# A change to a kernel

A Trainium2 kernel in Tile. Each change is traced through the code before it is run; then its result is given, and at the end why.

## The inputs

From the reference program:

~~~python
kernel_name = 'mk_pixart_seq_d2_seqx_r4_0e4c78'
~~~

The reference program's inputs, by name, type and shape:

~~~text
x: float32 [4, 512, 256]
cond_1024: float32 [4, 256]
ctx_1024: float32 [4, 64, 256]
mask_BxS2_bf0: bool [4, 64]
L0_xcond_ada_w: float32 [256, 1536]
L0_xcond_ada_b: float32 [1536]
L0_xcond_qkv_w: float32 [256, 768]
L0_xcond_qkv_b: float32 [768]
L0_xcond_sa_proj_w: float32 [256, 256]
L0_xcond_sa_proj_b: float32 [256]
L0_xcond_q_w: float32 [256, 256]
L0_xcond_q_b: float32 [256]
L0_xcond_kv_w: float32 [256, 512]
L0_xcond_kv_b: float32 [512]
L0_xcond_ca_proj_w: float32 [256, 256]
L0_xcond_ca_proj_b: float32 [256]
L0_xcond_fc1_w: float32 [256, 1024]
L0_xcond_fc1_b: float32 [1024]
L0_xcond_fc2_w: float32 [1024, 256]
L0_xcond_fc2_b: float32 [256]
L1_xcond_W_mod: float32 [256, 1536]
L1_xcond_b_mod: float32 [1536]
L1_xcond_W_qkv: float32 [256, 768]
L1_xcond_b_qkv: float32 [768]
L1_xcond_W_proj: float32 [256, 256]
L1_xcond_b_proj: float32 [256]
L1_xcond_W_qc: float32 [256, 256]
L1_xcond_b_qc: float32 [256]
L1_xcond_W_kvc: float32 [256, 512]
L1_xcond_b_kvc: float32 [512]
L1_xcond_W_cproj: float32 [256, 256]
L1_xcond_b_cproj: float32 [256]
L1_xcond_W_mlp1: float32 [256, 1024]
L1_xcond_b_mlp1: float32 [1024]
L1_xcond_W_mlp2: float32 [1024, 256]
L1_xcond_b_mlp2: float32 [256]
~~~

## The kernel

This version passes the check below. Lines that stand in the diff are not repeated here, as marked.

~~~python
from contextlib import ExitStack, nullcontext
import concourse.bass as bass
import concourse.tile as tile
from concourse import mybir
from concourse.masks import make_identity
from concourse._compat import with_exitstack
F32 = mybir.dt.float32
F32R = mybir.dt.float32r
I32 = mybir.dt.int32
AF = mybir.ActivationFunctionType
ALU = mybir.AluOpType
AX = mybir.AxisListType
PSUM = bass.MemoryType.PSUM
B, N, D, S, DF = 4, 512, 256, 64, 1024
NT = N // 128
EPS = 1e-6
SCALE = 0.25
BIG = 1e30
def rowb(ap, n=128):
    return ap.unsqueeze(0).broadcast_to([n, ap.shape[-1]])
def raw(ap):
    return ap.bitcast(F32)
class Stream:
    def __init__(self, gen, ahead=None):
        self.gen, self.used, self.done, self.ahead = gen, 0.0, False, ahead
    def step(self):
        try:
            with self.ahead() if self.ahead else nullcontext():
                self.used += next(self.gen) or 1.0
        except StopIteration:
            self.done = True
def side_by_side(*streams):
    live = [[s, s.used, q, r] for s, q, r in streams if not s.done]
    while live:
        e = min(live, key=lambda e: (e[0].used - e[1]) / (e[2] * e[3]))
        s, start, quota, _ = e
        if s.used - start >= quota - 1e-6:
            live.remove(e)
            continue
        s.step()
        if s.done:
            live.remove(e)
def run(gen):
    for _ in gen:
        pass
@with_exitstack
def tile_pixart2(ctx: ExitStack, tc: tile.TileContext, a: dict, out: bass.AP):
    nc = tc.nc
    pe, dve, act, pool, sp = nc.tensor, nc.vector, nc.scalar, nc.gpsimd, nc.sync
    const = ctx.enter_context(tc.tile_pool(name="const", bufs=1))
    wts = ctx.enter_context(tc.tile_pool(name="wts", bufs=1))
    work = ctx.enter_context(tc.tile_pool(name="work", bufs=2))
    psum = ctx.enter_context(tc.tile_pool(name="psum", bufs=2, space=PSUM))
    dram = ctx.enter_context(tc.tile_pool(name="dram", bufs=2, space=bass.MemoryType.DRAM))
    def bank(name, tag):
        return psum.tile([128, 512], F32, name=name, tag=tag, bufs=2 if tag in ("S", "ST") else 1)
# ... lines 57 to 64 stand in the diff
    condT = const.tile([128, 2, B], F32, name="condT")
    siluT = const.tile([128, 2, B], F32, name="siluT")
    one1 = const.tile([1, 128], F32R, name="one1")
    keep = const.tile([128, B], F32, name="keep")
    pair = const.tile([128, 32], F32, name="pair")
    pool.memset(pair, 0.0)
    for u in range(2):
        pool.memset(pair[64 * u:64 * u + 64, 16 * u:16 * u + 16], 1.0)
    mrow = const.tile([1, B * S], F32R, name="mrow")
    Qs = [const.tile([128, 2, 512], F32R, name=f"Qs{i}") for i in range(NQ)]
    Ks = [const.tile([128, 2, 512], F32R, name=f"Ks{i}") for i in range(NQ)]
    Kd = [dram.tile([128, 2, 2, B * S], F32, name=f"Kd{l}", bufs=1) for l in range(2)]
    Vd = [dram.tile([B, 128, 8, 32], F32, name=f"Vd{l}", bufs=1) for l in range(2)]
    L0 = dict(pre="L0_xcond_", mod="ada_w", modb="ada_b", qkv="qkv_w", qkvb="qkv_b", sp="sa_proj_w", spb="sa_proj_b",
              q="q_w", qb="q_b", kv="kv_w", kvb="kv_b", cp="ca_proj_w", cpb="ca_proj_b",
              f1="fc1_w", f1b="fc1_b", f2="fc2_w", f2b="fc2_b", lnctx=False, mask=True, gelu=AF.Gelu)
    L1 = dict(pre="L1_xcond_", mod="W_mod", modb="b_mod", qkv="W_qkv", qkvb="b_qkv", sp="W_proj", spb="b_proj",
              q="W_qc", qb="b_qc", kv="W_kvc", kvb="b_kvc", cp="W_cproj", cpb="b_cproj",
              f1="W_mlp1", f1b="b_mlp1", f2="W_mlp2", f2b="b_mlp2", lnctx=True, mask=False, gelu=AF.Gelu_apprx_tanh)
    LAY = (L0, L1)
    def inp(l, k):
        return a[LAY[l]["pre"] + LAY[l][k]]
    latest = []
    def split_into(wh, wl, src, ncol, nm, tag):
        nk = wh.shape[1]
        if ncol <= 256:
            pieces = [(slice(c, c + 2), slice(0, ncol)) for c in range(0, nk, 2)]
        else:
            pieces = [(slice(c, c + 1), slice(f, min(ncol, f + 512))) for f in range(0, ncol, 512) for c in range(nk)]
        for i, (cs, fs) in enumerate(pieces):
            shape = [cs.stop - cs.start, fs.stop - fs.start]
            stg = work.tile([128] + shape, F32, name=f"stg{nm}{i}", tag=tag, bufs=TB[tag])
            sp.dma_start(out=stg, in_=src[:, cs, fs])
            dve.tensor_copy(wh[:, cs, fs], stg)
            pool.tensor_tensor(wl[:, cs, fs], stg, raw(wh[:, cs, fs]), ALU.subtract)
            yield
    def load_split(l, key, nk, ncol, tag):
        wh = wts.tile([128, nk, ncol], F32R, name=f"{key}H{l}", tag=f"{key}H")
        wl = wts.tile([128, nk, ncol], F32R, name=f"{key}L{l}", tag=f"{key}L")
        W[l][key] = wh, wl
        yield from split_into(wh, wl, inp(l, key).rearrange("(c p) f -> p c f", p=128), ncol, f"{key}{l}", tag)
    def load_cols(l, key, n):
        t = wts.tile([128, n], F32, name=f"{key}c{l}", tag=f"{key}c")
        sp.dma_start(out=t, in_=inp(l, key).rearrange("(j p) -> p j", p=128))
        return t
    def load_row(l, key, lo, hi):
        t = wts.tile([128, hi - lo], F32, name=f"{key}r{l}", tag=f"{key}r")
        sp.dma_start(out=t, in_=rowb(inp(l, key)[lo:hi]))
        return t
    W = [dict(m={}), dict(m={})]
    def load_qkv(l, tag):
        W[l]["qkvbc"] = load_cols(l, "qkvb", 6)
# ... lines 117 to 123 stand in the diff
        yield from load_split(l, "q", 2, D, tag)
    def load_cp(l, tag):
        W[l]["cpbr"] = load_row(l, "cpb", 0, D)
        yield from load_split(l, "cp", 2, D, tag)
    def load_f1(l, tag):
# ... lines 129 to 135 stand in the diff
        for i, ((lh, ll), (rh, rl)) in enumerate(zip(lhs, rhs)):
            pe.matmul(out=out, lhsT=lh, rhs=rh, start=start and i == 0, stop=False)
            pe.matmul(out=out, lhsT=lh, rhs=rl, start=False, stop=False)
            pe.matmul(out=out, lhsT=ll, rhs=rh, start=False, stop=stop and i == n - 1)
    def tchunks(T, lo, hi):
        return [(T[:, 0, c, lo:hi], T[:, 1, c, lo:hi]) for c in range(2)]
    def wchunks(w, lo, hi):
        return [(w[0][:, c, lo:hi], w[1][:, c, lo:hi]) for c in range(w[0].shape[1])]
    def mod_cols(l, names):
        w = inp(l, "mod").rearrange("(c p) f -> p c f", p=128)
        m = W[l]["m"]
        if "mb" not in m:
            m["mb"] = load_cols(l, "modb", 12)
        mb = m["mb"]
        for name in names:
            i = dict(sh_a=0, s1_a=1, sh_m=3, s1_m=4)[name]
            wt = work.tile([128, 2, 256], F32, name=f"mw{l}{i}", tag="g1", bufs=TB["g1"])
            sp.dma_start(out=wt, in_=w[:, :, i * 256:(i + 1) * 256])
            t = wts.tile([128, 2, B], F32, name=f"{name}{l}", tag=f"{name}{l}")
            ps = bank(f"modp{l}{i}", "h1")
            for j in range(2):
                for c in range(2):
                    pe.matmul(out=ps[:, j * 4:j * 4 + 4], lhsT=wt[:, c, j * 128:(j + 1) * 128], rhs=siluT[:, c, :],
                              start=c == 0, stop=c == 1)
            for j in range(2):
                if name[1] == "1":
                    dve.tensor_scalar(t[:, j, :], ps[:, j * 4:j * 4 + 4], mb[:, 2 * i + j:2 * i + j + 1], 1.0, ALU.add, ALU.add)
                else:
                    dve.tensor_scalar(t[:, j, :], ps[:, j * 4:j * 4 + 4], mb[:, 2 * i + j:2 * i + j + 1], None, ALU.add)
            m[name] = t
# ... lines 166 to 172 stand in the diff
            for c in range(2):
# ... lines 174 to 182 stand in the diff
        st = work.tile([128, n, 6], F32, name=f"st{nm}", tag="st" + tg)
        mv = work.tile([128, n, 2], F32, name=f"mv{nm}", tag="mv" + tg)
        for t in range(n):
            dve.bn_stats(st[:, t, :], xt[:, t, :])
            dve.bn_aggr(mv[:, t, :], st[:, t, :])
        ve = work.tile([128, n], F32, name=f"ve{nm}", tag="ve" + tg)
        pool.tensor_scalar(ve, mv[:, :, 1], EPS, None, ALU.add)
        rs = work.tile([128, n], F32, name=f"rs{nm}", tag="rs" + tg)
        pool.tensor_tensor(rs, ve, mhalf[:, 0:n], ALU.pow)
        for t in range(n):
            dve.tensor_scalar(out[:, t, :], xt[:, t, :], mv[:, t, 0:1], rs[:, t:t + 1], ALU.subtract, ALU.mult)
    def turn2(ps, rows):
        for c in range(2):
            for t in range(2):
                pe.transpose(ps[:, c * 256 + t * 128:c * 256 + (t + 1) * 128], rows[:, t, c * 128:(c + 1) * 128], ident)
        return ps.rearrange("p (c n) -> p c n", c=2)
    def parts(H, L, y, lo=pool):
        dve.tensor_copy(H, y)
        lo.tensor_tensor(L, y, raw(H), ALU.subtract)
    def modulated(T, at, pt, b, sh, s1, nm, tag, lo=pool):
        y = work.tile([128, 2, 256], F32, name=f"y{nm}", tag=tag, bufs=TB[tag])
        for c in range(2):
            act.activation(y[:, c, :], pt[:, c, :], AF.Identity, bias=sh[:, c, b:b + 1], scale=s1[:, c, b:b + 1])
# ... lines 206 to 212 stand in the diff
            return bank(name, tags[nb[0] % len(tags)])
        l, b, nm = job.l, job.b, f"a{job.n}"
        m = W[l]["m"]
        w, bc = W[l]["qkv"], W[l]["qkvbc"]
        T = work.tile([128, 2, 2, 512], F32R, name=f"T{nm}", tag="T", bufs=1)
        for hf in range(2):
            xn = work.tile([128, 2, D], F32, name=f"xn{nm}{hf}", tag="xp", bufs=TB["xp"])
            ln_rows(xn, x[b][:, 2 * hf:2 * hf + 2, :], 2, f"{nm}{hf}", "p")
            yield 1
            pt = turn2(pbank(f"lnp{nm}{hf}"), xn)
            modulated(T, hf * 256, pt, b, m["sh_a"], m["s1_a"], f"{nm}{hf}", "xp", lo)
            yield 1
        job.qd = dram.tile([256, 3, 512], F32R, name=f"qd{job.n}", tag="qd", bufs=4)
        job.kd = dram.tile([256, 3, 512], F32R, name=f"kd{job.n}", tag="kd", bufs=4)
        Tc = tchunks(T, 0, 512)
        for j in range(2):
            for k, dst in ((0, job.qd), (2, job.kd)):
                un = f"{'qk'[k // 2]}{nm}{j}"
                ps = pbank(f"pr{un}")
                prods(ps, wchunks(w, (k + j) * 128, (k + j + 1) * 128), Tc)
                y = work.tile([128, 512], F32, name=f"y{un}", tag="xp", bufs=TB["xp"])
                act.activation(y, ps, AF.Identity, bias=bc[:, k + j:k + j + 1])
                cmp = work.tile([128, 2, 512], F32R, name=f"cmp{un}", tag="cmp", bufs=NC)
                parts(cmp[:, 0, :], cmp[:, 1, :], y, lo)
                put_rows(dst, cmp, j, k == 0)
                yield 6
        for t2 in range(2):
            ps = pbank(f"vp{nm}{t2}")
            for i in range(2):
                t = 2 * t2 + i
                prods(ps[:, i * 256:(i + 1) * 256], tchunks(T, t * 128, (t + 1) * 128), wchunks(w, 512, 768))
            for i in range(2):
                if 1 < job.n < B:
                    v = work.tile([128, 16, 17], F32, name=f"V{nm}{2 * t2 + i}", tag="xp", bufs=TB["xp"])
                else:
                    v = work.tile([128, 16, 17], F32, name=f"V{nm}{2 * t2 + i}", tag="V", bufs=8)
                pool.memset(v[:, :, 16:17], 1.0)
                r = lambda ap: ap.rearrange("p (h d) -> p h d", d=16)
                dve.tensor_tensor(v[:, :, 0:16], r(ps[:, i * 256:(i + 1) * 256]), r(W[l]["bv"]), ALU.add)
                if 1 < job.n < B:
                    vd = dram.tile([128, 16 * 17], F32, name=f"Vs{nm}{2 * t2 + i}", bufs=1)
                    sp.dma_start(out=vd, in_=v.rearrange("p h d -> p (h d)"))
                    v = vd
                job.V.append(v)
            yield 6
    def put_rows(dst, cmp, j, is_q):
        d = dst[128 * j:128 * j + 128]
        if is_q:
            sp.dma_start(out=raw(d[:, 0:2, :]), in_=raw(cmp))
            sp.dma_start(out=raw(d[:, 2, :]), in_=raw(cmp[:, 0, :]))
        else:
            sp.dma_start(out=raw(d[:, 0:2, :]), in_=raw(cmp[:, 0, :]).unsqueeze(1).broadcast_to([128, 2, 512]))
            sp.dma_start(out=raw(d[:, 2, :]), in_=raw(cmp[:, 1, :]))
    def stack(job, qd):
        n = (4 * job.n + qd) % NQ
        for dst, src in ((Qs[n], job.qd), (Ks[n], job.kd)):
            v = src.rearrange("(q i p r) g n -> q p (r g) i n", q=4, i=2, p=2)
            for par in range(2):
                ins = sp.dma_start(out=raw(dst[64 * par:64 * par + 48, :, :]), in_=raw(v[qd, par])).ins
        latest[:] = [ins]
        job.QK[qd] = (Qs[n], Ks[n])
    def self_pass1(job, qd):
        nm = f"s{job.n}_{qd}"
        Q, K = job.QK[qd]
        mx = work.tile([128, 16], F32, name=f"mx{nm}", tag="mx")
        for i in range(2):
            for qt in range(4):
                for par in range(2):
                    r = 64 * par
                    s = bank(f"S{nm}{i}{par}{qt}", "S")
                    pe.matmul(out=s, lhsT=Q[r:r + 62, i, qt * 128:(qt + 1) * 128], rhs=K[r:r + 62, i, :], start=True, stop=True)
                    k = par * 8 + i * 4 + qt
                    dve.tensor_reduce(mx[:, k:k + 1], s, AX.X, ALU.max, negate=True)
                    yield 1
        mhl = work.tile([128, 2, 2, 8], F32R, name=f"mhl{nm}", tag="mhl")
        mp = mx.rearrange("p (r k) -> p r k", r=2)
        dve.tensor_copy(mhl[:, :, 0, :], mp)
        dve.tensor_tensor(mhl[:, :, 1, :], mp, raw(mhl[:, :, 0, :]), ALU.subtract)
        pm = bank(f"pm{nm}", "S")
        pe.transpose(pm[0:32, 0:128], raw(mhl).rearrange("p r u k -> p (r u k)"), ident)
        mr = work.tile([32, 128], F32R, name=f"mr{nm}", tag="mr", bufs=1)
        act.copy(mr, pm[0:32, 0:128])
        for par in range(2):
            r = 64 * par + 62
            ins = sp.dma_start(out=raw(Q[r:r + 2, :, :]), in_=raw(mr[16 * par:16 * par + 16, :])).ins
        latest[:] = [ins]
        yield 1
    def self_pass2(job, qd):
        nm = f"t{job.n}_{qd}"
        Q, K = job.QK[qd]
        for kt in range(4):
            P = []
            for g in range(4):
                i, par = g // 2, g % 2
                r = 64 * par
                st = bank(f"ST{nm}{kt}{g}", "ST")
                pe.matmul(out=st, lhsT=K[r:r + 64, i, kt * 128:(kt + 1) * 128], rhs=Q[r:r + 64, i, :], start=True, stop=True)
                p = work.tile([128, 512], F32, name=f"P{nm}{kt}{g}", tag="P", bufs=NP)
                e = act.activation(p, st, AF.Exp, scale=SCALE).ins
                P.append(p)
                yield 1
            for g in range(4):
                mm = pe.matmul(out=pv[32 * g:32 * g + 17, :], lhsT=job.V[kt][:, 4 * qd + g, :], rhs=P[g], start=kt == 0, stop=kt == 3).ins
                if g == 0:
                    tc.add_manual_dep(mm, e.name, mybir.DependencyInfo(mybir.DependencyClass.Sync, mybir.DependencyReason.DATA),
                                      reason="side by side")
            yield 4
        oraw = work.tile([128, 512], F32, name=f"or{nm}", tag="oraw", bufs=1)
        act.copy(oraw, pv)
        pt = bank(f"op{nm}", "ST")
        for qt in range(4):
            pe.transpose(pt[:, qt * 128:(qt + 1) * 128], oraw[:, qt * 128:(qt + 1) * 128], ident)
        rl = work.tile([128, 4, 4, 1], F32, name=f"rl{nm}", tag="rl")
        lv = pt.rearrange("p (t g c) -> p t g c", t=4, g=4)
        dve.reciprocal(rl, lv[:, :, :, 16:17])
        ov = job.otok.rearrange("p t (q g d) -> p t q g d", q=4, g=4)
# ... lines 329 to 450 stand in the diff
                yield 2
            if i >= 1:
                turn(units[i - 1])
                yield 1
# ... lines 455 to 477 stand in the diff
            for i in range(2):
# ... lines 479 to 502 stand in the diff
        kt = work.tile([128, 2, 2, 512], F32R, name=f"kvT{l}", tag="G", bufs=1)
# ... lines 504 to 510 stand in the diff
        cv = a["ctx_1024"].rearrange("(i b) s d -> i b s d", b=2)
        for i in range(2):
            for bb in range(2):
# ... lines 514 to 520 stand in the diff
            pd = pt[:, c, :].rearrange("p (b s) -> p b s", b=B)
            for u in range(2):
                act.copy(Td[:, 0, c, :, u, :], pd)
                dve.tensor_tensor(Td[:, 1, c, :, u, :], pd, raw(Td[:, 0, c, :, u, :]), ALU.subtract)
        yield
        tk = [(Td[:, 0, c, :, 0, :], Td[:, 1, c, :, 0, :]) for c in range(2)]
        for j in range(2):
            ps = bank(f"kcp{nm}{j}", "h0")[:, 0:256]
            prods(ps, wchunks(kvw, j * 128, (j + 1) * 128), tk)
            y = work.tile([128, 2, 256], F32, name=f"kcy{nm}{j}", tag="g0", bufs=TB["g0"])
            act.activation(y[:, 0, :], ps, AF.Identity, bias=kvbc[:, j:j + 1])
            kc = work.tile([128, 2, 256], F32R, name=f"kcs{nm}{j}", tag="kc", bufs=1)
            parts(kc[:, 0, :], kc[:, 1, :], y[:, 0, :])
            sp.dma_start(out=Kd[l][:, j], in_=raw(kc))
            yield
        for b in range(B):
            ps = bank(f"vcp{nm}{b}", "h0")
            prods(ps[:, 0:256], [(T[:, 0, c, b * 128:(b + 1) * 128], T[:, 1, c, b * 128:(b + 1) * 128]) for c in range(2)],
                  wchunks(kvw, 256, 512))
            vt = work.tile([128, 8, 32], F32, name=f"vt{nm}{b}", tag="Vc", bufs=1)
            pool.memset(vt, 0.0)
            r = lambda ap: ap.rearrange("p (i u d) -> p i u d", u=2, d=16)
            for u in range(2):
                us = slice(64 * u, 64 * u + 64)
                dve.tensor_tensor(vt[us, :, 16 * u:16 * u + 16], r(ps[us, 0:256])[:, :, u, :], r(bvc[us])[:, :, u, :], ALU.add)
            sp.dma_start(out=Vd[l][b], in_=vt)
            yield
    sp.dma_start(out=x[0], in_=a["x"][0].rearrange("(t p) d -> p t d", p=128))
    for c in range(2):
        sp.dma_start(out=condT[:, c, :], in_=a["cond_1024"][:, c * 128:(c + 1) * 128].rearrange("b p -> p b"))
    act.activation(siluT, condT, AF.Silu)
# ... lines 552 to 558 stand in the diff
    for t, e in zip(Qs + Ks, [dve, dve, pool] * 2):
        e.memset(raw(t), 0.0)
    dve.memset(pv, 0.0)
# ... lines 562 to 568 stand in the diff
    mc = const.tile([128, B], I32, name="mc")
# ... lines 570 to 582 stand in the diff
            sp.dma_start(out=x[b], in_=a["x"][b].rearrange("(t p) d -> p t d", p=128))
            yield
        yield from mod_rows(0)
        yield from load_sp(0, "g1")
        yield from cross_prep(0)
        yield from load_q(0, "g1")
        yield from load_cp(0, "g1")
        yield from mod_cols(0, ("sh_m", "s1_m"))
        yield from load_f1(0, "g1")
        yield from load_f2(0, "g1")
# ... lines 593 to 609 stand in the diff
            beside.append((Stream(prepare(), None), QZ))
        if n == 0:
            early = (c for k in range(1, B) for c in pre(jobs[k], PTAGS))
            beside.append((Stream(early, lead(PP, n)), QE))
        elif n + 1 < B:
            for t in range(4):
                v = work.tile([128, 16, 17], F32, name=f"V{n + 1}_{t}", tag="V", bufs=8)
                sp.dma_start(out=v.rearrange("p h d -> p (h d)"), in_=jobs[n + 1].V[t])
                jobs[n + 1].V[t] = v
        elif n + 1 < NJ:
# ... lines 620 to 648 stand in the diff
def kernel(**inputs):
    import numpy as _np
    import concourse.bacc as _bacc
    import concourse.tile as _tile
    from concourse import mybir as _mybir
    from concourse.bass_utils import run_bass_kernel_spmd as _run
    nc = _bacc.Bacc("TRN2", target_bir_lowering=False, num_devices=1)
    arrays, args = {}, {}
    for name, v in inputs.items():
        v = _np.ascontiguousarray(v)
        if v.dtype.kind == "b":
            wide = _np.zeros(v.shape + (4,), _np.uint8)
            wide[..., 0] = v.view(_np.uint8)
            v = wide.view(_np.int32)[..., 0]
        arrays[f"in_{name}_dram"] = v
        args[name] = nc.dram_tensor(f"in_{name}_dram", v.shape, _mybir.dt.from_np(v.dtype), kind="ExternalInput").ap()
    outs = []
    for i, (shape, dtype) in enumerate(_OUTS):
        dt = _mybir.dt.from_np(_np.dtype(dtype))
        outs.append(nc.dram_tensor(f"out_{i}_dram", shape, dt, kind="ExternalOutput").ap())
    with _tile.TileContext(nc, schedule_with_timeline_sim=True) as tc:
        tile_pixart2(tc, args, outs[0])
    r = _run(nc, [arrays], core_ids=[0])
    return r.results[0]["out_0_dram"]
~~~

## The check

Each version is built for the chip and then run in the instruction-level simulator with its race detector on. The run must end, and the outputs must be finite and agree with the reference within bounds. A version can fail by a data race, a semaphore race, a deadlock, NaN or inf, wrong values, a read of memory that it has not written, or a refusal by the build. The simulator fills memory that was never written with NaN and refuses most reads of bytes that still belong to an earlier tile. Tile gives a tile its slot at its first write; tiles of one tag take their slots in the order in which the code first writes them, while other ready work may be reordered; a deadlock over slots is found when the kernel is built.

## Change 1, to the kernel above

~~~diff
--- before.py
+++ after.py
@@ -57,8 +57,7 @@
     pv = bank("pv", "pv")
     ident = const.tile([128, 128], F32, name="ident")
     make_identity(nc, ident)
-    blk = const.tile([128, 8], F32, name="blk")
-    dve.tensor_reduce(blk, ident.rearrange("p (h r) -> p h r", h=8), AX.X, ALU.add)
+    Kb = const.tile([128, 2, 2, 512], F32R, name="Kb")
     mhalf = const.tile([128, 4], F32, name="mhalf")
     pool.memset(mhalf, -0.5)
     x = [const.tile([128, NT, D], F32, name=f"x{b}") for b in range(B)]
@@ -117,7 +116,6 @@
         W[l]["bv"] = load_row(l, "qkvb", 512, 768)
         yield from load_split(l, "qkv", 2, 768, tag)
     def load_sp(l, tag):
-        W[l]["spbr"] = load_row(l, "spb", 0, D)
         yield from load_split(l, "sp", 2, D, tag)
     def load_q(l, tag):
         W[l]["qbc"] = load_cols(l, "qb", 2)
@@ -129,7 +127,6 @@
         W[l]["f1bc"] = load_cols(l, "f1b", 8)
         yield from load_split(l, "f1", 2, DF, tag)
     def load_f2(l, tag):
-        W[l]["f2br"] = load_row(l, "f2b", 0, D)
         yield from load_split(l, "f2", 8, D, tag)
     def prods(out, lhs, rhs, start=True, stop=True):
         n = len(lhs)
@@ -166,7 +163,7 @@
             yield
     def mod_rows(l):
         w = inp(l, "mod").rearrange("(c p) f -> p c f", p=128)
-        for name, i in (("g_a", 2), ("g_m", 5)):
+        for name, i, bias in (("g_a", 2, "spb"), ("g_m", 5, "f2b")):
             wt = work.tile([128, 2, 256], F32, name=f"mw{l}{i}", tag="g1", bufs=TB["g1"])
             sp.dma_start(out=wt, in_=w[:, :, i * 256:(i + 1) * 256])
             ps = bank(f"modp{l}{i}", "h1")
@@ -174,9 +171,11 @@
                 pe.matmul(out=ps[0:B, 0:256], lhsT=siluT[:, c, :], rhs=wt[:, c, :], start=c == 0, stop=c == 1)
             bt = work.tile([B, 2, 256], F32, name=f"mgb{l}{i}", tag="g1", bufs=TB["g1"])
             sp.dma_start(out=bt[:, 0, :], in_=rowb(inp(l, "modb")[i * 256:(i + 1) * 256], B))
-            dve.tensor_tensor(bt[:, 1, :], ps[0:B, 0:256], bt[:, 0, :], ALU.add)
-            gd = dram.tile([B, 256], F32, name=f"{name}d{l}", tag=f"{name}d{l}", bufs=1)
-            sp.dma_start(out=gd, in_=bt[:, 1, :])
+            sp.dma_start(out=bt[:, 1, :], in_=rowb(inp(l, bias), B))
+            dve.tensor_tensor(bt[:, 0, :], ps[0:B, 0:256], bt[:, 0, :], ALU.add)
+            dve.tensor_tensor(bt[:, 1, :], bt[:, 0, :], bt[:, 1, :], ALU.mult)
+            gd = dram.tile([B, 512], F32, name=f"{name}d{l}", tag=f"{name}d{l}", bufs=1)
+            sp.dma_start(out=gd, in_=bt.rearrange("b u d -> b (u d)"))
             W[l]["m"][name] = gd
             yield
     def ln_rows(out, xt, n, nm, tg):
@@ -206,7 +205,7 @@
         parts(T[:, 0, :, at:at + 256], T[:, 1, :, at:at + 256], y, lo)
     class Job:
         pass
-    def pre(job, tags=("mq",), lo=pool):
+    def pre(job, tags=("h0",), lo=pool):
         nb = [0]
         def pbank(name):
             nb[0] += 1
@@ -329,122 +328,134 @@
         dve.tensor_tensor(ov[:, :, qd], lv[:, :, :, 0:16], rl.broadcast_to([128, 4, 4, 16]), ALU.mult)
         yield 1
     def gate_row(l, name, b, nm):
-        g = work.tile([128, D], F32, name=f"{name}{nm}", tag=name, bufs=1)
-        sp.dma_start(out=g, in_=W[l]["m"][name][b:b + 1, :].broadcast_to([128, D]))
+        g = work.tile([128, 2, D], F32, name=f"{name}{nm}", tag=name, bufs=1)
+        sp.dma_start(out=g.rearrange("p u d -> p (u d)"), in_=W[l]["m"][name][b:b + 1, :].broadcast_to([128, 2 * D]))
         return g
     def cross_keys(job):
         l, b, nm = job.l, job.b, f"x{job.n}"
-        kc = work.tile([128, 2, 2, 1, S], F32, name=f"kc{nm}", tag="kc", bufs=1)
-        sp.dma_start(out=kc[:, :, :, 0, :], in_=Kd[l][:, :, :, b * S:(b + 1) * S])
+        for g in range(8):
+            rows = slice(16 * g, 16 * g + 16)
+            sp.dma_start(out=raw(Kb[rows, :, :, S * g:S * (g + 1)]), in_=Kd[l][rows, :, :, b * S:(b + 1) * S])
         job.Vc = work.tile([128, 8, 32], F32, name=f"Vc{nm}", tag="Vc", bufs=1)
         sp.dma_start(out=job.Vc, in_=Vd[l][b])
-        job.Kb = work.tile([128, 2, 2, 512], F32R, name=f"Kb{nm}", tag="Kb", bufs=1)
-        for j in range(2):
-            for h in range(2):
-                pool.tensor_tensor(job.Kb[:, j, h].rearrange("p (g k) -> p g k", g=8), kc[:, j, h].broadcast_to([128, 8, S]),
-                                   blk.unsqueeze(2).broadcast_to([128, 8, S]), ALU.mult)
-    def post(job, hf, tags):
-        l, b, nm = job.l, job.b, f"p{job.n}_{hf}_"
-        w, m = W[l], W[l]["m"]
-        sx = x[b][:, 2 * hf:2 * hf + 2, :]
-        g, nb = f"g{hf}", [0]
-        def hbank(name):
-            nb[0] += 1
-            return bank(name, tags[nb[0] % len(tags)])
-        def new_T(un):
-            return work.tile([128, 2, 2, 256], F32R, name=f"T{un}{nm}", tag=f"T{hf}", bufs=1)
-        def tmp(un, shape=(2, 256)):
-            return work.tile([128] + list(shape), F32, name=f"{un}{nm}", tag=g, bufs=TB[g])
-        def next_weights(load):
-            if l == 0 and b == B - 1:
+    class Half:
+        def __init__(self, job, hf, lane, nm):
+            self.tags, self.g, self.tT, self.bT, self.tO = lane
+            self.job, self.hf, self.nm, self.nb = job, hf, f"{nm}{job.n}_{hf}_", 0
+            self.sx = x[job.b][:, 2 * hf:2 * hf + 2, :]
+        def bank(self, name):
+            self.nb += 1
+            return bank(f"{name}{self.nm}", self.tags[self.nb % len(self.tags)])
+        def T(self, un):
+            return work.tile([128, 2, 2, 256], F32R, name=f"T{un}{self.nm}", tag=self.tT, bufs=self.bT)
+        def tmp(self, un, shape=(2, 256)):
+            return work.tile([128] + list(shape), F32, name=f"{un}{self.nm}", tag=self.g, bufs=TB[self.g])
+        def next_weights(self, load):
+            job = self.job
+            if job.l == 0 and job.b == B - 1:
                 job.used[load] = job.used.get(load, 0) + 1
                 if job.used[load] == 2:
-                    run(load(1, g))
-        def rows_T(rows, un):
-            T = new_T(un)
-            pt = turn2(hbank(f"tp{un}{nm}"), rows)
+                    run(load(1, self.g))
+        def rows_T(self, rows, un):
+            T = self.T(un)
+            pt = turn2(self.bank(f"tp{un}"), rows)
             act.copy(T[:, 0], pt)
             dve.tensor_tensor(T[:, 1], pt, raw(T[:, 0]), ALU.subtract)
             return T
-        def project(T, wk, un):
-            ps = hbank(f"{un}{nm}")
+        def project(self, T, wk, un):
+            ps = self.bank(un)
             for i in range(2):
                 prods(ps[:, i * 256:(i + 1) * 256], tchunks(T, i * 128, (i + 1) * 128), wchunks(wk, 0, D))
             return ps.rearrange("p (t d) -> p t d", t=2)
-        def add_gated(ps, bias, gate, un):
-            t = tmp(f"gt{un}")
-            dve.tensor_tensor(t, ps, bias.unsqueeze(1).broadcast_to([128, 2, D]), ALU.add)
-            pool.tensor_tensor(t, t, gate.unsqueeze(1).broadcast_to([128, 2, D]), ALU.mult)
-            pool.tensor_tensor(sx, sx, t, ALU.add)
+        def gate(self, name):
+            g = gate_row(self.job.l, name, self.job.b, self.nm)
+            pool.tensor_tensor(self.sx, self.sx, g[:, 1:2, :].broadcast_to([128, 2, D]), ALU.add)
+            return g[:, 0:1, :].broadcast_to([128, 2, D])
+        def add_gated(self, ps, gate, un):
+            t = self.tmp(f"gt{un}")
+            dve.tensor_tensor(t, ps, gate, ALU.mult)
+            for i in range(2):
+                fast(self.job).tensor_tensor(self.sx[:, i, :], self.sx[:, i, :], t[:, i, :], ALU.add)
+    def fast(job):
+        return dve if job.n == NJ - 1 else pool
+    def stage_a(job, hf, lane, laneq):
+        o, oq = Half(job, hf, lane, "p"), Half(job, hf, laneq, "p")
+        l, b, nm, w, sx = job.l, job.b, o.nm, W[job.l], o.sx
+        gate = o.gate("g_a")
+        T = o.rows_T(job.otok[:, 2 * hf:2 * hf + 2, :], "o")
+        yield 1
+        o.add_gated(o.project(T, w["sp"], "sp"), gate, "a")
+        yield 3
+        o.next_weights(load_sp)
         if hf == 0:
-            job.g_a = gate_row(l, "g_a", b, nm)
             cross_keys(job)
-        T = rows_T(job.otok[:, 2 * hf:2 * hf + 2, :], "o")
-        yield 1
-        add_gated(project(T, w["sp"], "sp"), w["spbr"], job.g_a, "a")
-        yield 3
-        next_weights(load_sp)
-        xn = tmp("xc")
-        ln_rows(xn, sx, 2, f"c{nm}", g)
-        yield 1
-        T = rows_T(xn, "c")
+        xn = o.tmp("xc")
+        ln_rows(xn, sx, 2, f"c{nm}", o.g)
+        yield 1
+        T = o.rows_T(xn, "c")
         pool.tensor_tensor(sx, sx, w["cpbr"].unsqueeze(1).broadcast_to([128, 2, D]), ALU.add)
         yield 1
-        ps = hbank(f"qc{nm}").rearrange("p (j n) -> p j n", j=2)
-        y = tmp("yq")
+        ps = o.bank("qc").rearrange("p (j n) -> p j n", j=2)
+        y = o.tmp("yq")
         for j in range(2):
             prods(ps[:, j, :], wchunks(w["q"], j * 128, (j + 1) * 128), tchunks(T, 0, 256))
         for j in range(2):
             act.activation(y[:, j, :], ps[:, j, :], AF.Identity, bias=w["qbc"][:, j:j + 1])
-        Q = work.tile([128, 2, 2, 256], F32R, name=f"Q{nm}", tag=f"T{hf}", bufs=1)
-        parts(Q[:, 0], Q[:, 1], y)
+        job.Q[hf] = Q = oq.T("q")
+        parts(Q[:, 0], Q[:, 1], y, fast(job))
         yield 3
-        next_weights(load_q)
-        oT = work.tile([128, 2, 256], F32, name=f"oT{nm}", tag=f"oT{hf}", bufs=1)
+        o.next_weights(load_q)
+        job.done["a", hf] = True
+    def stage_b(job, hf, lane):
+        while ("a", hf) not in job.done:
+            lanes["a"].step()
+        o = Half(job, hf, lane, "p")
+        l, b, nm, w, sx, Q = job.l, job.b, o.nm, W[job.l], o.sx, job.Q[hf]
+        oT = work.tile([128, 2, 256], F32, name=f"oT{nm}", tag=o.tO, bufs=1)
         units = [(qt, j) for qt in range(2) for j in range(2)]
         E, Pt = {}, {}
         def scores(u):
             qt, j = u
             un = f"{nm}{qt}{j}"
-            s = hbank(f"cS{un}")
+            s = o.bank(f"cS{qt}{j}")
             qh, ql = (Q[:, h, j, qt * 128:(qt + 1) * 128] for h in range(2))
             masked = LAY[l]["mask"]
             sv = s.rearrange("p (h k) -> p h k", h=8)
-            pe.matmul(out=s, lhsT=qh, rhs=job.Kb[:, j, 0], start=True, stop=False)
-            pe.matmul(out=s, lhsT=qh, rhs=job.Kb[:, j, 1], start=False, stop=False)
-            pe.matmul(out=s, lhsT=ql, rhs=job.Kb[:, j, 0], start=False, stop=not masked)
+            pe.matmul(out=s, lhsT=qh, rhs=Kb[:, j, 0], start=True, stop=False)
+            pe.matmul(out=s, lhsT=qh, rhs=Kb[:, j, 1], start=False, stop=False)
+            pe.matmul(out=s, lhsT=ql, rhs=Kb[:, j, 0], start=False, stop=not masked)
             if masked:
                 pe.matmul(out=sv, lhsT=one1, rhs=mrow[:, b * S:(b + 1) * S].unsqueeze(1).broadcast_to([1, 8, S]),
                           start=False, stop=True)
-            mx = work.tile([128, 8], F32, name=f"mxx{un}", tag="mx" + g)
+            mx = work.tile([128, 8], F32, name=f"mxx{un}", tag="mx" + o.g)
             dve.tensor_reduce(mx, sv, AX.X, ALU.max)
-            e = tmp(f"E{un}", (8, S))
+            e = o.tmp(f"E{qt}{j}", (8, S))
             dve.tensor_tensor(e, sv, mx.unsqueeze(2).broadcast_to([128, 8, S]), ALU.subtract)
             act.activation(e, e, AF.Exp, scale=SCALE)
             E[u] = e
         def turn(u):
             un = f"{nm}{u[0]}{u[1]}"
             ef = E.pop(u).rearrange("p h k -> p (h k)")
-            pt = hbank(f"cT{un}")
+            pt = o.bank(f"cT{u[0]}{u[1]}")
             for i in range(4):
                 pe.transpose(pt[:, i * 128:(i + 1) * 128], ef[:, i * 128:(i + 1) * 128], ident)
-            p = tmp(f"cP{un}", (512,))
+            p = o.tmp(f"cP{u[0]}{u[1]}", (512,))
             if LAY[l]["mask"]:
                 act.mul(p, pt, keep[:, b:b + 1])
             else:
                 act.copy(p, pt)
             Pt[u] = p
         def values(qt):
-            o = hbank(f"cO{nm}{qt}").rearrange("p (v j n) -> p v j n", v=2, j=2)
+            ov = o.bank(f"cO{qt}").rearrange("p (v j n) -> p v j n", v=2, j=2)
             for j in range(2):
                 p = Pt.pop((qt, j))
                 for v in range(2):
                     for i in range(4):
-                        pe.matmul(out=o[32 * i:32 * i + 32, v, j, :], lhsT=pair if v else job.Vc[:, 4 * j + i, :],
+                        pe.matmul(out=ov[32 * i:32 * i + 32, v, j, :], lhsT=pair if v else job.Vc[:, 4 * j + i, :],
                                   rhs=p[:, i * 128:(i + 1) * 128], start=True, stop=True)
             rl = work.tile([128, 2, 128], F32, name=f"rlx{nm}{qt}", tag="rlx", bufs=1)
-            dve.reciprocal(rl, o[:, 1])
-            dve.tensor_tensor(oT[:, :, qt * 128:(qt + 1) * 128], o[:, 0], rl, ALU.mult)
+            dve.reciprocal(rl, ov[:, 1])
+            dve.tensor_tensor(oT[:, :, qt * 128:(qt + 1) * 128], ov[:, 0], rl, ALU.mult)
         for i in range(len(units) + 1):
             if i < len(units):
                 scores(units[i])
@@ -455,23 +466,28 @@
                 if i % 2 == 0:
                     values(units[i - 1][0])
                     yield 2
-        T = new_T("x")
-        parts(T[:, 0], T[:, 1], oT)
-        yield 1
-        dve.tensor_tensor(sx, project(T, w["cp"], "cp"), sx, ALU.add)
+        T = o.T("x")
+        parts(T[:, 0], T[:, 1], oT, fast(job))
+        yield 1
+        dve.tensor_tensor(sx, o.project(T, w["cp"], "cp"), sx, ALU.add)
         yield 3
-        next_weights(load_cp)
-        if hf == 0:
-            job.g_m = gate_row(l, "g_m", b, nm)
-        xn = tmp("xm")
-        ln_rows(xn, sx, 2, f"m{nm}", g)
-        yield 1
-        T = new_T("m")
-        modulated(T, 0, turn2(hbank(f"tpm{nm}"), xn), b, m["sh_m"], m["s1_m"], f"m{nm}", g)
-        yield 1
-        G = work.tile([128, 8, 256], F32, name=f"G{nm}", tag="T" if hf else "G", bufs=1)
+        o.next_weights(load_cp)
+        job.done["b", hf] = True
+    def stage_c(job, hf, lane):
+        while ("b", hf) not in job.done:
+            lanes["b"].step()
+        o = Half(job, hf, lane, "b")
+        l, b, nm, w, m = job.l, job.b, o.nm, W[job.l], W[job.l]["m"]
+        xn = o.tmp("xm")
+        ln_rows(xn, o.sx, 2, f"m{nm}", o.g)
+        gate = o.gate("g_m")
+        yield 1
+        T = o.T("m")
+        modulated(T, 0, turn2(o.bank("tpm"), xn), b, m["sh_m"], m["s1_m"], f"m{nm}", o.g, fast(job))
+        yield 1
+        G = work.tile([128, 8, 256], F32, name=f"G{nm}", tag=o.tO, bufs=1)
         for f2 in range(4):
-            ps = hbank(f"f1{nm}{f2}")
+            ps = o.bank(f"f1{f2}")
             for i in range(2):
                 f = 2 * f2 + i
                 prods(ps[:, i * 256:(i + 1) * 256], wchunks(w["f1"], f * 128, (f + 1) * 128), tchunks(T, 0, 256))
@@ -479,24 +495,24 @@
                 f = 2 * f2 + i
                 act.activation(G[:, f, :], ps[:, i * 256:(i + 1) * 256], AF.Identity, bias=w["f1bc"][:, f:f + 1])
             yield 3
-        next_weights(load_f1)
+        o.next_weights(load_f1)
         act.activation(G, G, LAY[l]["gelu"])
-        ps = hbank(f"f2{nm}")
+        ps = o.bank("f2")
         for f2 in range(4):
             fs = slice(2 * f2, 2 * f2 + 2)
-            H = work.tile([128, 2, 256], F32R, name=f"H{nm}{f2}", tag=f"H{hf}", bufs=HB)
-            L = work.tile([128, 2, 256], F32R, name=f"L{nm}{f2}", tag=f"L{hf}", bufs=HB)
-            parts(H, L, G[:, fs, :], dve if f2 in FD else pool)
+            H = work.tile([128, 2, 256], F32R, name=f"H{nm}{f2}", tag="H", bufs=HB)
+            L = work.tile([128, 2, 256], F32R, name=f"L{nm}{f2}", tag="L", bufs=HB)
+            parts(H, L, G[:, fs, :], dve if f2 in FD else fast(job))
             for i in range(2):
                 prods(ps[:, i * 256:(i + 1) * 256],
                       [(H[:, u, i * 128:(i + 1) * 128], L[:, u, i * 128:(i + 1) * 128]) for u in range(2)],
                       [(w["f2"][0][:, 2 * f2 + u, :], w["f2"][1][:, 2 * f2 + u, :]) for u in range(2)],
                       start=f2 == 0 and i == 0, stop=f2 == 3 and i == 1)
             yield 3
-        add_gated(ps.rearrange("p (t d) -> p t d", t=2), w["f2br"], job.g_m, "m")
+        o.add_gated(ps.rearrange("p (t d) -> p t d", t=2), gate, "m")
         if l == 1:
-            sp.dma_start(out=out[b].rearrange("(t p) d -> p t d", p=128)[:, 2 * hf:2 * hf + 2, :], in_=sx)
-        next_weights(load_f2)
+            sp.dma_start(out=out[b].rearrange("(t p) d -> p t d", p=128)[:, 2 * hf:2 * hf + 2, :], in_=o.sx)
+        o.next_weights(load_f2)
         yield 1
     def cross_prep(l):
         nm = f"k{l}"
@@ -504,7 +520,7 @@
         kvw = (kt[:, 0], kt[:, 1])
         yield from split_into(kt[:, 0], kt[:, 1], inp(l, "kv").rearrange("(c p) f -> p c f", p=128), 512, f"kv{l}", "g0")
         kvbc = load_cols(l, "kvb", 4)
-        bvc = work.tile([128, D], F32, name=f"bvc{l}", tag="oT0", bufs=1)
+        bvc = work.tile([128, D], F32, name=f"bvc{l}", tag="oT", bufs=1)
         sp.dma_start(out=bvc, in_=rowb(inp(l, "kvb")[256:512]))
         yield
         ct = work.tile([128, 2, D], F32, name=f"ctx{l}", tag="g0", bufs=TB["g0"])
@@ -514,7 +530,7 @@
                 sp.dma_start(out=ct[64 * bb:64 * bb + 64, i, :], in_=cv[i, bb])
         if LAY[l]["lnctx"]:
             ln_rows(ct, ct, 2, nm, "g0")
-        T = work.tile([128, 2, 2, 512], F32R, name=f"T{nm}", tag="Kb", bufs=1)
+        T = Kb
         Td = T.rearrange("p h c (b u s) -> p h c b u s", b=B, u=2)
         pt = turn2(bank(f"ctp{nm}", "h0"), ct)
         for c in range(2):
@@ -552,7 +568,7 @@
     run(mod_cols(0, ("sh_a", "s1_a")))
     run(load_qkv(0, "g0"))
     sp.dma_start(out=x[1], in_=a["x"][1].rearrange("(t p) d -> p t d", p=128))
-    ones = work.tile([2, 8, 128], F32R, name="ones", tag="otok", bufs=1)
+    ones = work.tile([2, 8, 128], F32R, name="ones", tag="otok", bufs=2)
     pool.memset(raw(ones), 1.0)
     pool.memset(raw(one1), 1.0)
     o2 = raw(ones).rearrange("p a b -> p (a b)").rearrange("p (i n) -> p i n", i=2)
@@ -562,7 +578,7 @@
     for t in Ks:
         for par in range(2):
             sp.dma_start(out=raw(t[64 * par + 62:64 * par + 64, :, :]), in_=o2)
-    mu = work.tile([1, B * S], I32, name="mu", tag="oT1", bufs=1)
+    mu = work.tile([1, B * S], I32, name="mu", tag="oT", bufs=1)
     msk = a["mask_BxS2_bf0"]
     sp.dma_start(out=mu, in_=msk.rearrange("b s -> (b s)").unsqueeze(0))
     pool.tensor_scalar(mrow, mu, -BIG, None, ALU.mult)
@@ -570,13 +586,12 @@
     for u in range(2):
         sp.dma_start(out=mc[64 * u:64 * u + 64, :], in_=msk.rearrange("b s -> s b"))
     pool.tensor_scalar(keep, mc, -1.0, 1.0, ALU.mult, ALU.add)
-    jobs = []
+    jobs, NJ = [], 2 * B
     for n in range(2 * B):
         j = Job()
         j.n, j.l, j.b = n, n // B, n % B
-        j.V, j.QK, j.used = [], {}, {}
+        j.V, j.QK, j.used, j.Q, j.done = [], {}, {}, {}, {}
         jobs.append(j)
-    NJ = len(jobs)
     NS = 4 * NJ
     def prepare():
         for b in range(2, B):
@@ -593,17 +608,26 @@
         yield from mod_cols(1, ("sh_a", "s1_a", "sh_m", "s1_m"))
         yield from mod_rows(1)
         yield from cross_prep(1)
+        pool.memset(raw(Kb), 0.0)
     def lead(p, n):
         o = p[n] if isinstance(p, (list, tuple)) else p
         return (lambda: tc.high_priority(offset=o)) if o else None
     def quad(s):
         return jobs[s // 4], s % 4
-    run(pre(jobs[0], ["mq", "S", "ST"], dve))
+    run(pre(jobs[0], ["h0", "S", "ST"], dve))
     stack(jobs[0], 0)
     stack(jobs[0], 1)
     first = Stream((c for s in range(NS) for c in self_pass1(*quad(s))), lead(P1, 0))
     while first.used < 17 + AHEAD:
         first.step()
+    halves = [(j, k) for j in jobs for k in range(2)][:-1]
+    lanes = dict(a=Stream(c for j, k in halves for c in stage_a(j, k, LA, LB)),
+                 b=Stream(c for j, k in halves for c in stage_b(j, k, LB)),
+                 c=Stream(c for j, k in halves for c in stage_c(j, k, LC)))
+    def due(n, f):
+        h = 2 * (n - 1)
+        db, dc = (DB, DC) if n < NJ - 1 else (DB + (DB7 - DB) * f, DC + (DC7 - DC) * f)
+        return dict(a=9 * (h + min(2, 2 * f * SA)), b=20 * (h + 2 * f - db), c=27 * (h + 2 * f - dc))
     for n in range(NJ + 1):
         beside = []
         if n == 0:
@@ -620,29 +644,35 @@
             if n + 1 == B:
                 run(load_qkv(1, "xp"))
             beside.append((Stream(pre(jobs[n + 1]), lead(PP, n)), QP))
-        if n >= 1:
-            end = n == NJ
-            beside.append((Stream(post(jobs[n - 1], 0, TAIL[0] if end else ["h0"]), lead(PH, n)), QH))
-            beside.append((Stream(post(jobs[n - 1], 1, TAIL[1] if end else ["h1"]), lead(PH, n)), QH))
         if n == NJ:
-            side_by_side(*[(st, 1e9, 1.0) for st, _ in beside])
+            last = jobs[-1]
+            t = Stream(c for g in (stage_a(last, 1, LA2, LB2), stage_b(last, 1, LB2), stage_c(last, 1, LC2)) for c in g)
+            LA[0][:], LB[0][:], LC[0][:] = TA, TB_, TC
+            side_by_side((t, 1e9, 1.0), *[(st, 1e9, r) for st, r in zip(lanes.values(), RT)])
             break
         job = jobs[n]
-        job.otok = work.tile([128, NT, D], F32, name=f"ot{n}", tag="otok", bufs=1)
+        job.otok = work.tile([128, NT, D], F32, name=f"ot{n}", tag="otok", bufs=2)
         for u in range(4):
             s = 4 * n + u
             steps = [(Stream(self_pass2(job, u), lead(P2, n)), 33.0, 1.0)]
             if s + 2 < NS:
                 stack(*quad(s + 2))
             steps.append((first, 17.0, 1.0))
+            if n >= 1:
+                to = due(n, (u + 1) / 4)
+                steps += [(st, to[k] - st.used, 1.0) for k, st in lanes.items() if to[k] > st.used]
             side_by_side(*steps, *[(st, q / 4 if u < 3 else 1e9, q / 4e9 if u == 3 else 1.0) for st, q in beside])
-TB = dict(g0=3, g1=3, xp=3)
-TAIL = (["h0", "mq", "S"], ["h1", "ST"])
+TB = dict(g0=2, gb=2, g1=2, xp=2)
+LA, LB, LC = (["h0"], "g0", "Ta", 1, None), (["h2"], "gb", "Q", 2, "oT"), (["h1"], "g1", "Tc", 1, "G")
+LA2, LB2, LC2 = (["h0", "ST"], "xp", "cmp", 1, None), (["h0", "ST"], "xp", "Q", 2, "kc"), (["h0", "ST"], "xp", "cmp", 1, "T")
+TA, TB_, TC = ["h0", "S"], ["h2", "S"], ["h1", "S"]
+RT = (1.0, 1.0, 1.0)
+SA, DB, DC, DB7, DC7 = 1.3, 0.6, 1.4, 0.3, 0.8
 NQ, NP, HB, NC = 3, 4, 2, 1
 FD = (1, 3)
 P1, P2, PP, PH = 0, 0, 0, 0
-QP, QH, QE, QZ = 80.0, 50.0, 200.0, 80.0
-PTAGS = ("mq",)
+QP, QE, QZ = 80.0, 200.0, 80.0
+PTAGS = ("h0",)
 AHEAD = 0
 _INS = None
 _OUTS = [((4, 512, 256), "float32")]
~~~

### Trace

1. Hunks in order.
- `blk` goes; const `Kb` [128,2,2,512] F32R arrives.
- `spbr` and `f2br` loads go.
- `mod_rows` writes a [B,512] DRAM row holding gate and gate*bias.
- `pre` defaults to tag "h0".
- `gate_row` yields [128,2,D]. `cross_keys` writes eight diagonal blocks of `Kb` by DMA.
- `post` becomes class `Half` plus `stage_a`, `stage_b`, `stage_c`, with flags in `job.done` and new tags "gb", "Ta", "Q", "Tc", "oT", "G", "H", "L" and bank "h2".
- `cross_prep` uses `Kb` as its T, and `bvc` moves to tag "oT".
- "otok" gets two slots; "mu" moves to "oT".
- `prepare` ends with a memset of `Kb`.
- Three long-lived streams `lanes`, paced by `due`, replace the per-job `post` streams. Constants change.

2. PSUM banks: "pv" 1, "S" 2, "ST" 2, "h0", "h1", "h2" 1 each. 1+2+2+3 = 8, exactly the eight banks the Trainium skill's PSUM page gives. "mq" has no printed user left. This closes.

3. Gate algebra. The old form was x + (ps+bias)*g; the new one is x + g*bias + ps*g. `bt[:, 0, :]` holds g, `bt[:, 1, :]` holds g*bias, and `gate` adds row 1 and returns row 0. The values agree. The DRAM row is [B,512], read as `broadcast_to([128, 2 * D])`, also 512 wide.

4. Are `Kb`'s off-diagonal blocks zero when `scores` reads them? `Td` fills `Kb` in `cross_prep(0)` and `cross_prep(1)`, then `pool.memset(raw(Kb), 0.0)` follows. `cross_keys` writes rows 16g..16g+15, columns 64g..64g+63, the same block diagonal as the old `blk` mask. The last quarter gives beside streams 1e9, so `prepare` drains before the lanes start at n = 1. The condition at its append is `if n == 0:`. On the printed lines this closes.

5. Units per stage. `stage_a`: 1+3+1+1+3 = 9. `stage_b`: cumulative use after its steps is 2, 4, 5, 7, 8, 10, 12, 13, 14, 16, 17, 20. `stage_c`: 1+1+12+12+1 = 27. These match the 9, 20 and 27 in `due`.

6. When is a flag set? `stage_a` ends with `yield 3`, then `o.next_weights(load_q)`, `job.done["a", hf] = True`. After `used` reaches 9 the generator is still parked on that yield. The next `next()` sets the flag, and inside the same call the comprehension enters `stage_a` for the following half and runs to its first yield. `stage_b` ends the same way. So in the lanes setting a flag also issues the first step of the next half, where there is one.

7. What does that first step read? For `stage_a` it is `o.gate("g_a")` and `T = o.rows_T(job.otok[:, 2 * hf:2 * hf + 2, :], "o")`. `turn2` transposes columns 0..127 and 128..255, so all four head quarters are read. Each quarter is written at the end of `self_pass2(job, qd)` by the tensor_tensor into `ov[:, :, qd]`, 64 columns per quarter u.

8. Paces at n = 1, where h = 0. Targets for a: 5.85, 11.7, 17.55, 18. For b: -2, 8, 18, 28. For c (27*(2f-1.4)): -24.3, -10.8, 2.7, 16.2.
- u = 0: a runs 1, 4, 5, 6. b and c are not listed.
- u = 1: a starts at 6 and goes to 9. b's first step finds ("a",0) unset and steps a to 10, entering job 0's second half, whose otok is complete. a stops at 13. b runs 2, 4, 5, 7, 8.
- u = 2: a starts at 13 with quota 4.55, b at 8 with quota 10, c at 0 with quota 2.7, so c is listed for the first time.

9. u = 2 in detail. All keys start at zero and `min` takes the first in the list, so pass2, `first`, a and b take one step each (a to 14, b to 10), then c steps. `stage_c(jobs[0], 0)` opens with `while ("b", hf) not in job.done: lanes["b"].step()`. b runs 12, 13, 14, 16, 17, 20; the flag is still unset, so b is stepped again. That call sets ("b",0) and enters `stage_b(jobs[0], 1)`, which opens with `while ("a", hf) not in job.done: lanes["a"].step()`. a goes 15, 18, and is stepped once more: ("a",1) is set and `stage_a(jobs[1], 0)` starts.

10. Does `jobs[1].otok` hold its data then? n = 1 is the iteration that allocates it. Only u = 0 and u = 1 have finished, so columns 0..127 are written. `self_pass2(jobs[1], 2)` has taken about one of its steps, and the quarter for u = 3 has not been created. The transposes of columns 128..255 are issued before any writer exists in program order. Tile tracks dependencies in the order written, so the later writes merely wait behind this read. Nothing holds the read back.

11. What lies in those bytes? "otok" has two slots: `ones` takes one, `ot0` the other, `ot1` the one `ones` held. `ones` touched only partitions 0 and 1, so elsewhere columns 128..255 of token tiles 0 and 1 were never written. The transpose reads unwritten bytes or bytes of the earlier tile.

12. Could another schedule avoid it? The issue order comes from Python counters, with no hardware timing in them. If c had not forced it, b would have crossed into half 1 at u = 3 and met a parked at 18, with quarter 3 still missing.

13. `Vc` and `Kb` rewritten too early? At n = 2, u = 0, a starts at 19 with quota 4.85 and b at 28 with quota 10. a at 22 has key 0.62; b at 34 has 0.6, so b goes to 36 (`values(1)`) before `cross_keys(jobs[1])`. The margin is narrow, but the order holds, and no slot cycle appears there.

14. Weighing. Banks, gate algebra, zero blocks and the first `Vc` handover close. The early `rows_T` on `jobs[1].otok` is certain on every schedule and is no slot cycle, so the build should finish. The forecast is a read of bytes that `ot1` has not written.

Verdict before the run: it reads memory that it has not written, or goes out of bounds (chance of passing: 4 in 100).

### Result

The version deadlocked.

~~~text
DeadlockException: Deadlock detected!
Tile qbc1_6830 (needed by I-6831, InstDMACopy from kernel.py::107) is waiting for a slot of tag 'qbc' of pool 'wts' (bufs=1); all of that tag's slots are held by qbc0_771.
Tile cpbr1_7555 (needed by I-7556, InstDMACopy from kernel.py::111) is waiting for a slot of tag 'cpbr' of pool 'wts' (bufs=1); all of that tag's slots are held by cpbr0_790.
Tile f1bc1_7964 (needed by I-7965, InstDMACopy from kernel.py::107) is waiting for a slot of tag 'f1bc' of pool 'wts' (bufs=1); all of that tag's slots are held by f1bc0_904.
Tile g_mb0_1__3244 (needed by I-3245, InstDMACopy from kernel.py::332) is waiting for a slot of tag 'g_m' of pool 'work' (bufs=1); all of that tag's slots are held by g_mb0_0__2465.
Tile Vcx1_3128 (needed by I-3129, InstDMACopy from kernel.py::340) is waiting for a slot of tag 'Vc' of pool 'work' (bufs=1); all of that tag's slots are held by Vcx0_1977.
Tile cT01p0_0__2267 (needed by I-2268, InstMatmult from kernel.py::441) is waiting for a slot of tag 'h2' of pool 'psum' (bufs=1); all of that tag's slots are held by cS10p0_0__2208.
Tile E10p0_0__2215 (needed by I-2216, InstTensorTensor from kernel.py::433) is waiting for a slot of tag 'gb' of pool 'work' (bufs=2); all of that tag's slots are held by E01p0_0__2144, cP00p0_0__2184.
Tile g_ap2_0__3866 (needed by I-3867, InstDMACopy from kernel.py::332) is waiting for a slot of tag 'g_a' of pool 'work' (bufs=1); all of that tag's slots are held by g_ap1_1__3209.
Tile gtap1_1__3336 (needed by I-3337, InstTensorTensor from kernel.py::376) is waiting for a slot of tag 'g0' of pool 'work' (bufs=2); all of that tag's slots are held by yqp0_1__2412, yqp1_0__3191.
Tile Va50_6352 (needed by I-6353, InstMemset from kernel.py::248) is waiting for a slot of tag 'V' of pool 'work' (bufs=8); all of that tag's slots are held by V3_0_2884, V3_1_2886, V3_2_2888, V3_3_2890, Va40_4884, Va41_4887, Va42_4978, Va43_4981.
[cut]
~~~

## Trying a fix

The cycle lies in `stage_b(jobs[0], 0)`. `gb` has two slots, held by `E01p0_0_` and `cP00p0_0_`, so `E10p0_0_` waits. `E01` is freed by the transposes into `cT01p0_0_`; they wait for the one `h2` bank, held by `cS10p0_0_`, which only `E10` drains. `TB` cut the slots from three to two, while `scores(units[i])` before `turn(units[i - 1])` needs three. Turning first needs two and takes no SBUF, in `LB2`'s `xp` as well. The other printed waits look downstream; the list is cut. Steps 6, 9 and 10 found a second fault: each flag must precede its last yield. Then `stage_a` may read `W[1]["cpbr"]` before lane b runs `load_cp`, so that row belongs in `load_q`.

~~~diff
--- before.py
+++ after.py
@@ -120,7 +120,7 @@
     def load_q(l, tag):
         W[l]["qbc"] = load_cols(l, "qb", 2)
+        W[l]["cpbr"] = load_row(l, "cpb", 0, D)
         yield from load_split(l, "q", 2, D, tag)
     def load_cp(l, tag):
-        W[l]["cpbr"] = load_row(l, "cpb", 0, D)
         yield from load_split(l, "cp", 2, D, tag)
     def load_f1(l, tag):
@@ -404,7 +404,7 @@
         job.Q[hf] = Q = oq.T("q")
         parts(Q[:, 0], Q[:, 1], y, fast(job))
+        job.done["a", hf] = True
         yield 3
         o.next_weights(load_q)
-        job.done["a", hf] = True
     def stage_b(job, hf, lane):
         while ("a", hf) not in job.done:
@@ -458,7 +458,4 @@
             dve.tensor_tensor(oT[:, :, qt * 128:(qt + 1) * 128], ov[:, 0], rl, ALU.mult)
         for i in range(len(units) + 1):
-            if i < len(units):
-                scores(units[i])
-                yield 2
             if i >= 1:
                 turn(units[i - 1])
@@ -467,11 +464,14 @@
                     values(units[i - 1][0])
                     yield 2
+            if i < len(units):
+                scores(units[i])
+                yield 2
         T = o.T("x")
         parts(T[:, 0], T[:, 1], oT, fast(job))
         yield 1
         dve.tensor_tensor(sx, o.project(T, w["cp"], "cp"), sx, ALU.add)
+        job.done["b", hf] = True
         yield 3
         o.next_weights(load_cp)
-        job.done["b", hf] = True
     def stage_c(job, hf, lane):
         while ("b", hf) not in job.done:
~~~

At most one earlier `gb` or `xp` tile is still needed when `stage_b` writes the next, so two slots suffice. Lane a now stops at 18 per job, when all of `otok` is written. At n = 2, u = 0, b stands at 36 before a goes from 22 to 23, so `Kb` and `Vc` are rewritten after their last reads. No space is added. The risk is the tail, where lanes share `g_a`, `g_m`, "H" and "L"; no cycle appears there. Chance of passing: 77 in 100.

The patched version deadlocked.

~~~text
DeadlockException: Deadlock detected!
Tile g_ap7_0__11602 (needed by I-11603, InstDMACopy from kernel.py::332) is waiting for a slot of tag 'g_a' of pool 'work' (bufs=1); all of that tag's slots are held by g_ap7_1__11591.
Tile g_mb7_0__12044 (needed by I-12045, InstDMACopy from kernel.py::332) is waiting for a slot of tag 'g_m' of pool 'work' (bufs=1); all of that tag's slots are held by g_mb6_1__11516.
If the tiles on a line above must be live at the same time, raise bufs= for their tag or give some of them another tag.
  line 699, in kernel: with _tile.TileContext(nc, schedule_with_timeline_sim=True) as tc:
~~~

### A second try, on top of the first

The first faults are gone, the `gb` and `h2` waits with them; another one shows, in the tail, which the first forecast misjudged. Before n == NJ, lane c passes 351 and forces b to 280. Stream t takes one step and writes `g_ap7_1_`. Lane a writes `g_ap7_0_` into the same single slot of `g_a`; then b's first step enters `stage_b(last, 0)` and runs all of lane a. So a's `sp` and `qc` take `h0` before t's `sp`. Lane a waits for `g_a`, and t, which must free it, waits behind a for `h0`. `g_mb6_1_` likely stays because b and c queue for `S` behind a. The one slot was safe while halves ran in turn. Stream t needs its own slot for both gates; `oraw` is the same size and idle then.

~~~diff
--- before.py
+++ after.py
@@ -328,6 +328,6 @@
         dve.tensor_tensor(ov[:, :, qd], lv[:, :, :, 0:16], rl.broadcast_to([128, 4, 4, 16]), ALU.mult)
         yield 1
-    def gate_row(l, name, b, nm):
-        g = work.tile([128, 2, D], F32, name=f"{name}{nm}", tag=name, bufs=1)
+    def gate_row(l, name, b, nm, tag):
+        g = work.tile([128, 2, D], F32, name=f"{name}{nm}", tag=tag, bufs=1)
         sp.dma_start(out=g.rearrange("p u d -> p (u d)"), in_=W[l]["m"][name][b:b + 1, :].broadcast_to([128, 2 * D]))
         return g
@@ -369,5 +369,6 @@
             return ps.rearrange("p (t d) -> p t d", t=2)
         def gate(self, name):
-            g = gate_row(self.job.l, name, self.job.b, self.nm)
+            tag = "oraw" if self.job.n == NJ - 1 and self.hf == 1 else name
+            g = gate_row(self.job.l, name, self.job.b, self.nm, tag)
             pool.tensor_tensor(self.sx, self.sx, g[:, 1:2, :].broadcast_to([128, 2, D]), ALU.add)
             return g[:, 0:1, :].broadcast_to([128, 2, D])
~~~

Only half 1 of the last job takes `oraw`, after the last `self_pass2` has used it, and its `g_a` tile is done before its `g_m` tile comes. Lane a then no longer depends on t, so `h0` and `S` drain. Both tiles take 2048 bytes per partition, so no space is added. Shared tags "Q", "H", "L" and `rlx` recount within their slots. What remains is wrong values or a race that no build has yet reached. Chance of passing: 80 in 100.

The patched version passed the check.

The run confirms that both wait cycles are gone and that the check passes; the patched version was not run on a chip. It cures the faults. It gives up one overlap: the next unit's `scores` used to be issued before the previous `turn`. No run tested alone the moved flags, the move of `cpbr` or the separate tag for `g_m`, so none is proven necessary.

## Why change 1 failed

The settled slot rules decide: a tile takes its slot at its first write, in the order in which the code writes the tiles of its tag, and the slot is free only after the last use. Three tiles of `stage_b` overlapped in a tag of two. The old `post` ran the same loop on one bank too, and `TB = dict(g0=3, g1=3, xp=3)` protected it.

The second cycle follows the same rule across two streams. If one stream must free a slot for another, the bank that it still needs for that must not wait, in the code's order, behind a bank that the other stream cannot write or let go before it gets the slot. `while ("a", hf) not in job.done: lanes["a"].step()` breaks this in the tail, because it runs a whole half of one stream between two steps of the other. Before the change both halves of a job shared gate tiles that `post` fetched once, at `hf == 0`.

On a chip. The build stops while the instructions are being ordered, so no program exists and nothing reaches a chip.

The trace in hindsight. Step 13 ended with "no slot cycle appears there", which speaks only of the `Vc` and `Kb` handover. Step 14 says of the early `rows_T` alone that it "is no slot cycle, so the build should finish", and that conclusion about the whole build is the false step. No step walked the "gb" slots, though step 1 named the tag and step 5 listed the loop's yields. Step 2 counted banks for space only, never for who frees them. No step followed the streams into n == NJ, where the second cycle lay after the first fix. Step 1 also wrongly lists "G" among the new tags: the old `post` and `cross_prep` already used it. Nothing turned on that.

The arithmetic of steps 8 and 9 recounts correctly. The early `rows_T` on `jobs[1].otok` follows from the printed counters, but its outcome was never run, because the build stopped first. So step 14 also ranked it wrongly: a slot deadlock comes before any simulated read. The patched version lacks that fault: `job.done["a", hf] = True` now precedes `yield 3`, so forcing the flag no longer enters the next half.

To carry over. When a change cuts a tag's `bufs` or moves a stage to a new tag, walk that tag's live tiles in first-write order together with the banks of the same loop. A tile that must be written before a bank is let go must not need a slot whose release waits for that same bank. Where streams share a tag, walk it again in the order in which their steps are really issued, forced steps included.
